# A change to a kernel

A Trainium2 kernel in raw Bass. Each change is traced through the code before it is run; then its result is given, and at the end why.

## The inputs

From the reference program:

~~~python
kernel_name = 'mk_macaron_d2_jaxref_r8_bc55f7'
~~~

The reference program's inputs, by name, type and shape:

~~~text
L0_attn_x: float32 [8, 512, 128]
L0_attn_Wq: float32 [1024, 128]
L0_attn_Wk: float32 [1024, 128]
L0_attn_Wv: float32 [1024, 128]
L0_attn_Wo: float32 [128, 1024]
L0_attn_bo: float32 [128]
L0_ffn_w_gate: float32 [352, 128]
L0_ffn_w_up: float32 [352, 128]
L0_ffn_w_down: float32 [128, 352]
L1_attn_w_qkv: float32 [6, 128, 384]
L1_attn_w_out: float32 [6, 128, 128]
L1_attn_b_out: float32 [6, 128]
L1_attn_gamma: float32 [6, 128]
L1_attn_beta: float32 [6, 128]
L1_ffn_Wg: float32 [8, 128]
L1_ffn_W1: float32 [8, 256, 128]
L1_ffn_W2: float32 [8, 256, 128]
L1_ffn_W3: float32 [8, 128, 256]
~~~

## The kernel

This version passes the check below. Parts that the changes do not touch are left out, as marked.

~~~python
from contextlib import ExitStack
import concourse.bass as bass
from concourse import mybir
F32 = mybir.dt.float32
I32 = mybir.dt.int32
F16 = mybir.dt.float16
ALU = mybir.AluOpType
ACT = mybir.ActivationFunctionType
AX = mybir.AxisListType
ds = bass.ds
P = 128
NB = 8
TPB = 4
SEQ = TPB * P
NT = NB * TPB
HEADS, DH = 16, 64
PAIRS = HEADS // 2
UPP = 2 * TPB
INTER = 352
INTER_PAD = 384
BLK = 16
E = 8
EH = 256
DEPTH = 6
LN_EPS = 1e-5
SM_EPS = 1e-10
W_ATTN = 64.0
W_MOE = 256.0
EXP_MASK = 0x7F800000
RSQRT_SEED = float(0x5F3759DF)
ROUND_TO_HALF = 1.5 * 2.0 ** 22
class Chain:
    def __init__(self, eng, sem, base=0):
        self.eng, self.sem, self.base, self.n = eng, sem, base, 0
    def link(self, ins):
        self.n += 1
        ins.then_inc(self.sem, 1)
        self.eng.wait_ge(self.sem, self.base + self.n)
LN_LINKS = 15
FP4_LINKS = 8
def ln_stats(nc, ch, src, w):
    v, n = nc.vector, src.shape[1]
    for t in range(n):
# ... lines 44 to 49 left out
    ch.link(v.scalar_tensor_tensor(out=s, in0=even[:, :, 2], scalar=P * LN_EPS, in1=odd[:, :, 2], op0=ALU.add, op1=ALU.add))
    v.tensor_scalar(mean, mean, 0.5, None, ALU.mult)
    ch.link(v.scalar_tensor_tensor(out=gap, in0=gap, scalar=0.25, in1=gap, op0=ALU.mult, op1=ALU.mult))
    ch.link(v.scalar_tensor_tensor(out=var, in0=s, scalar=1.0 / P, in1=gap, op0=ALU.mult, op1=ALU.add))
    ch.link(v.tensor_scalar(y.bitcast(I32), var.bitcast(I32), -0.5, RSQRT_SEED, ALU.mult, ALU.add))
    for _ in range(3):
        ch.link(v.tensor_tensor(s, y, y, ALU.mult))
        ch.link(v.scalar_tensor_tensor(out=s, in0=s, scalar=-0.5, in1=var, op0=ALU.mult, op1=ALU.mult))
        ch.link(v.scalar_tensor_tensor(out=y, in0=s, scalar=1.5, in1=y, op0=ALU.add, op1=ALU.mult))
def ln_apply(nc, src, dst, w, first=0):
    for t in range(src.shape[1]):
        c = slice(first + t, first + t + 1)
        last = nc.vector.tensor_scalar(dst[:, t, :], src[:, t, :], w["mean"][:, c], w["rstd"][:, c], ALU.subtract, ALU.mult)
    return last
def layer_norm(nc, ch, src, dst, w):
    ln_stats(nc, ch, src, w)
    ch.link(ln_apply(nc, src, dst, w))
def fp4_grid(nc, ch, src, q, scale, w):
    n = src.shape[1]
    nb = n // BLK
    amax, rs = w["amax"][:, 0:nb], w["rscale"][:, 0:nb]
    y, m = w["ratio"][:, 0:n], w["magic"][:, 0:n]
    blk = lambda a: a.rearrange("p (b k) -> p b k", k=BLK)
    wide = lambda a: a.unsqueeze(2).to_broadcast([P, nb, BLK])
    ch.link(nc.vector.tensor_reduce(amax, blk(src), AX.X, ALU.max, apply_absolute_value=True))
    ch.link(nc.vector.tensor_scalar(scale, amax, 1.0 / 6.0, 1e-12, ALU.mult, ALU.max))
    ch.link(nc.vector.reciprocal(rs, scale))
    ch.link(nc.vector.tensor_tensor(blk(y), blk(src), wide(rs), ALU.mult))
    ch.link(nc.vector.tensor_scalar(m.bitcast(I32), y.bitcast(I32), EXP_MASK, None, ALU.bitwise_and))
    ch.link(nc.vector.tensor_scalar(m, m, 1.0, ROUND_TO_HALF, ALU.max, ALU.mult))
    ch.link(nc.vector.tensor_tensor(y, y, m, ALU.add))
    ch.link(nc.vector.tensor_tensor(q, y, m, ALU.subtract))
def fp4_rescale(nc, q, scale, dst):
    nb = q.shape[1] // BLK
    return nc.gpsimd.tensor_tensor(dst.rearrange("p (b k) -> p b k", k=BLK), q.rearrange("p (b k) -> p b k", k=BLK),
                                   scale.unsqueeze(2).to_broadcast([P, nb, BLK]), ALU.mult)
def ln_scratch(sb, tag, n=TPB):
    return {"stats": sb(f"{tag}_stats", [P, n, 6]), **{x: sb(f"{tag}_{x}", [P, n]) for x in ("mean", "gap", "var", "rstd", "tmp")}}
class Scope:
    def __init__(self, nc, ctx, tag):
        self.nc, self.ctx, self.tag = nc, ctx, tag
    def sb(self, name, shape, dt=F32):
        return self.ctx.enter_context(self.nc.sbuf_tensor(f"{self.tag}_{name}", shape, dt))
    def bank(self, name, n=1):
        shape = [P, 512] if n == 1 else [P, n, 512]
        return self.ctx.enter_context(self.nc.psum_tensor(f"{self.tag}_{name}", shape, F32))
    def sem(self, name):
        return self.ctx.enter_context(self.nc.semaphore(f"{self.tag}_{name}"))
def load_stage(nc, mem, dram):
    with ExitStack() as ctx:
# ... lines 100 to 108 left out
        zeroed, loaded, chain, q_done, dq_done, turned = (
            s.sem(n) for n in ("zeroed", "loaded", "chain", "q_done", "dq_done", "turned"))
        REST = INTER - 2 * P
        with nc.Block() as block:
            @block.sync
            def _(sp):
                sp.wait_ge(zeroed, 2)
                for i, name in enumerate(("w_gate", "w_up")):
                    dst = wgu[:, i * INTER_PAD:(i + 1) * INTER_PAD].rearrange("p (j k) -> p j k", k=P)
                    sp.dma_start(dst[:, 0:2, :], dram[name][0:2 * P, :].rearrange("(j p) k -> p j k", p=P)).then_inc(loaded, 16)
                    sp.dma_start(dst[0:REST, 2, :], dram[name][2 * P:INTER, :]).then_inc(loaded, 16)
                sp.dma_start(wd[:], dram["w_down"]).then_inc(loaded, 16)
                x_tiles = dram["x"].rearrange("b (q p) d -> p (b q) d", p=P)
                for b in range(NB):
                    sp.dma_start(mem["x"][:, b * TPB:(b + 1) * TPB, :], x_tiles[:, b * TPB:(b + 1) * TPB, :])\
                      .then_inc(mem["x_loaded"], 16)
                for i, name in enumerate(("wqT", "wkT", "wvT")):
                    sp.dma_start(mem["w_attn"][:, i, :], dram[name]).then_inc(mem["attn_w_loaded"], 16)
                sp.dma_start(mem["woT"][:], dram["woT"].rearrange("(g k) n -> k g n", k=P)).then_inc(mem["attn_w_loaded"], 16)
                sp.dma_start(mem["bo"][:], dram["bo"].to_broadcast([P, P])).then_inc(mem["attn_w_loaded"], 16)
            @block.scalar
            def _(act):
                act.dma_start(mem["w12T"][:, :, 0:EH], dram["w1T"]).then_inc(mem["moe_w_loaded"], 16)
                act.dma_start(mem["w12T"][:, :, EH:2 * EH], dram["w2T"]).then_inc(mem["moe_w_loaded"], 16)
                act.dma_start(mem["w3T"][:], dram["w3T"].rearrange("e (j p) d -> p e j d", p=P)).then_inc(mem["moe_w_loaded"], 16)
                act.dma_start(mem["wgT"][:], dram["wgT"]).then_inc(mem["moe_w_loaded"], 16)
                act.dma_start(mem["wqkv"][:], dram["w_qkv"].rearrange("l d n -> d l n")).then_inc(mem["l1_w_loaded"], 16)
                act.dma_start(mem["wv1T"][:], dram["wv1T"].rearrange("l c d -> c l d")).then_inc(mem["l1_w_loaded"], 16)
                act.dma_start(mem["wout"][:], dram["w_out"].rearrange("l c j -> c l j")).then_inc(mem["l1_w_loaded"], 16)
                act.dma_start(mem["gammaT"][:], dram["gammaT"]).then_inc(mem["l1_w_loaded"], 16)
                act.dma_start(mem["betaT"][:], dram["betaT"]).then_inc(mem["l1_w_loaded"], 16)
                act.dma_start(mem["boutb"][:], dram["b_out"].to_broadcast([P, DEPTH, P])).then_inc(mem["l1_w_loaded"], 16)
                act.wait_ge(turned, 3)
                nc.scalar.copy(mem["wguT"][:, 0:INTER], banks[0][:, 0:INTER])
                nc.scalar.copy(mem["wguT"][:, INTER:2 * INTER], banks[1][:, 0:INTER])
                nc.scalar.copy(mem["wdT"][:], banks[2][:, 0:INTER_PAD])
            @block.gpsimd
            def _(pool):
                ident = mem["ident"]
                nc.gpsimd.memset(ident[:], 0.0).then_inc(dq_done, 1)
                pool.wait_ge(dq_done, 1)
                nc.gpsimd.affine_select(out=ident[:], in_=ident[:], compare_op=ALU.not_equal, fill=1.0, base=0,
                                        pattern=[[-1, P]], channel_multiplier=1)
                nc.gpsimd.memset(dq_d[:, INTER:INTER_PAD], 0.0)
                pool.wait_ge(q_done, 1)
                fp4_rescale(nc, q_gu[:], sc_gu[:], dq_gu[:])
                pool.wait_ge(q_done, 2)
                fp4_rescale(nc, q_d[:], sc_d[:], dq_d[:, 0:INTER]).then_inc(dq_done, 1)
            @block.vector
            def _(dve):
                for i in range(2):
                    last = nc.vector.memset(wgu[96:P, i * INTER_PAD + 2 * P:(i + 1) * INTER_PAD], 0.0).then_inc(zeroed, 1)
                for e in range(E):
                    nc.vector.memset(mem["rank"][:, e:e + 1], float(E - e))
                dve.wait_ge(loaded, 80)
                ch = Chain(dve, chain)
                fp4_grid(nc, ch, wgu[:], q_gu[:], sc_gu[:], w)
                nc.vector.sem_inc(q_done, 1)
                fp4_grid(nc, ch, wd[:], q_d[:], sc_d[:], w)
                nc.vector.sem_inc(q_done, 1)
                dve.wait_ge(mem["x_loaded"], 16 * NB)
            @block.tensor
            def _(pe):
                pe.wait_ge(dq_done, 2)
                for i, src in enumerate((dq_gu[:, 0:INTER_PAD], dq_gu[:, INTER_PAD:], dq_d[:])):
                    for j in range(3):
                        last = nc.tensor.transpose(banks[i][:, j * P:(j + 1) * P], src[:, j * P:(j + 1) * P], mem["ident"][:])
                    last.then_inc(turned, 1)
def ffn_stage(nc, mem, tag):
    UT = 2
    UPG = 4
    GT = UT * UPG
    UNITS = NT // UT
    with ExitStack() as ctx:
        s = Scope(nc, ctx, tag)
        lnw = ln_scratch(s.sb, "ln", GT)
        w = {"amax": s.sb("amax", [P, GT * P // BLK]), "rscale": s.sb("rscale", [P, GT * P // BLK]),
             "ratio": s.sb("ratio", [P, GT * P]), "magic": s.sb("magic", [P, GT * P])}
        xn = s.sb("xn", [P, GT, P])
        xg = s.sb("xg", [P, GT * P])
        xsc = s.sb("xsc", [P, GT * P // BLK])
        xq = s.sb("xq", [P, GT * P])
        xqT = [s.sb(f"xqT{i}", [P, GT * P]) for i in range(2)]
        silu, h = (s.sb(n, [P, UT, INTER]) for n in ("silu", "h"))
        hg = [s.sb(f"hg{i}", [P, UT * INTER]) for i in range(2)]
        hsc = [s.sb(f"hsc{i}", [P, UT * INTER // BLK]) for i in range(2)]
        hq = [s.sb(f"hq{i}", [P, UT, INTER_PAD]) for i in range(2)]
        hqT = [s.sb(f"hqT{i}", [P, UT, INTER_PAD]) for i in range(2)]
        gate, up, turn_h = (s.bank(n, UT) for n in ("gate", "up", "turn_h"))
        turn_x, down = s.bank("turn_x"), s.bank("down")
        (chain, xg_done, xq_done, x_turned, xqT_ready, gu_done, silu_done, h_done, hg_done, hq_done, h_turned,
         hqT_ready, down_done, added, padded) = (s.sem(n) for n in (
             "chain", "xg_done", "xq_done", "x_turned", "xqT_ready", "gu_done", "silu_done", "h_done", "hg_done",
             "hq_done", "h_turned", "hqT_ready", "down_done", "added", "padded"))
        X_LINKS = LN_LINKS + FP4_LINKS
        LINKS = X_LINKS + UPG * (1 + FP4_LINKS)
        HALF = GT * P // 2
        with nc.Block() as block:
            @block.vector
            def _(dve):
                def x_part(g, ch):
                    layer_norm(nc, ch, mem["x"][:, ds(g * GT, GT), :], xn[:], lnw)
                    if not isinstance(g, int):
                        dve.wait_ge(xq_done, g)
                    fp4_grid(nc, ch, xn[:].rearrange("p t d -> p (t d)"), xg[:], xsc[:], w)
                    nc.vector.sem_inc(xg_done, 1)
                def add(n):
                    dve.wait_ge(down_done, n + 1)
                    xt = mem["x"][:, ds(((n + UNITS - 1) & (UNITS - 1)) * UT, UT), :]
                    nc.vector.scalar_tensor_tensor(out=xt, in0=down[:, 0:UT * P].rearrange("p (t d) -> p t d", d=P), scalar=0.5,
                                                   in1=xt, op0=ALU.mult, op1=ALU.add).then_inc(added, 1)
                pre = Chain(dve, chain)
                x_part(0, pre)
                with dve.Fori(0, NT // GT // 2) as gg:
                    for k in range(2):
                        g = gg * 2 + k
                        ch = Chain(dve, chain, g * LINKS + pre.n)
                        for v in range(UPG):
                            n = g * UPG + v
                            i = v % 2
                            dve.wait_ge(silu_done, n + 1)
                            ch.link(nc.vector.tensor_tensor(h[:], silu[:], up[:, :, 0:INTER], ALU.mult))
                            nc.vector.sem_inc(h_done, 1)
                            fp4_grid(nc, ch, h[:].rearrange("p t i -> p (t i)"), hg[i][:], hsc[i][:], w)
                            nc.vector.sem_inc(hg_done, 1)
                            if v == 0:
                                x_part((g + 1) & (NT // GT - 1) if k else g + 1, ch)
                            add(n)
                        assert ch.n == LINKS
                add(UNITS)
            @block.gpsimd
            def _(pool):
                nc.gpsimd.memset(hq[0][:, :, INTER:INTER_PAD], 0.0).then_inc(padded, 1)
                nc.gpsimd.memset(hq[1][:], 0.0).then_inc(hq_done, 1)
                def x_part(g):
                    pool.wait_ge(xg_done, g + 1)
                    if not isinstance(g, int):
                        pool.wait_ge(x_turned, 2 * g)
                    fp4_rescale(nc, xg[:], xsc[:], xq[:]).then_inc(xq_done, 1)
                x_part(0)
                with pool.Fori(0, NT // GT // 2) as gg:
                    for k in range(2):
                        g = gg * 2 + k
                        for v in range(UPG):
                            pool.wait_ge(hg_done, g * UPG + v + 1)
                            i = v % 2
                            blocks = "p (t b k) -> p t b k"
                            nc.gpsimd.tensor_tensor(
                                hq[i][:, :, 0:INTER].rearrange("p t (b k) -> p t b k", k=BLK),
                                hg[i][:].rearrange(blocks, t=UT, k=BLK),
                                hsc[i][:].rearrange("p (t b) -> p t b", t=UT).unsqueeze(3)
                                .to_broadcast([P, UT, INTER // BLK, BLK]), ALU.mult).then_inc(hq_done, 1)
                            if v == 0:
                                x_part(g + 1)
            @block.scalar
            def _(act):
                def silu_gate(n):
                    act.wait_ge(gu_done, n + 1)
                    nc.scalar.activation(silu[:], gate[:, :, 0:INTER], ACT.Silu).then_inc(silu_done, 1)
                def h_out(n, v):
                    act.wait_ge(h_turned, n + 1)
                    nc.scalar.copy(hqT[(v + 1) % 2][:], turn_h[:, :, 0:INTER_PAD]).then_inc(hqT_ready, 1)
                def x_out(g, k):
                    for j in range(2):
                        act.wait_ge(x_turned, 2 * g + j + 1)
                        nc.scalar.copy(xqT[k][:, j * HALF:(j + 1) * HALF], turn_x[:]).then_inc(xqT_ready, 1)
                x_out(0, 0)
                silu_gate(0)
                with act.Fori(0, NT // GT // 2) as gg:
                    for k in range(2):
                        g = gg * 2 + k
                        for v in range(UPG):
                            n = g * UPG + v
                            act.wait_ge(h_done, n + 1)
                            silu_gate(n + 1)
                            h_out(n, v)
                            if v == 1:
                                x_out(g + 1, 1 - k)
                h_out(UNITS, UPG)
            @block.tensor
            def _(pe):
                def gate_up(v, k):
                    for t in range(UT):
                        lhs = xqT[k][:, (v * UT + t) * P:(v * UT + t + 1) * P]
                        nc.tensor.matmul(gate[:, t, 0:INTER], lhs, mem["wguT"][:, 0:INTER], start=True, stop=True)
                        last = nc.tensor.matmul(up[:, t, 0:INTER], lhs, mem["wguT"][:, INTER:2 * INTER], start=True, stop=True)
                    last.then_inc(gu_done, 1)
                def turn(g):
                    pe.wait_ge(xq_done, g + 1)
                    for j in range(2):
                        if j or not isinstance(g, int):
                            pe.wait_ge(xqT_ready, 2 * g + j)
                        for t in range(GT // 2):
                            c = j * HALF + t * P
                            last = nc.tensor.transpose(turn_x[:, t * P:(t + 1) * P], xq[:, c:c + P], mem["ident"][:])
                        last.then_inc(x_turned, 1)
                def way_down(n, v):
                    i = (v + 1) % 2
                    pe.wait_ge(hq_done, n + 1)
                    for t in range(UT):
                        for j in range(3):
                            last = nc.tensor.transpose(turn_h[:, t, j * P:(j + 1) * P], hq[i][:, t, j * P:(j + 1) * P],
                                                       mem["ident"][:])
                    last.then_inc(h_turned, 1)
                    pe.wait_ge(hqT_ready, n + 1)
                    pe.wait_ge(added, n)
                    for t in range(UT):
                        for j in range(3):
                            last = nc.tensor.matmul(down[:, t * P:(t + 1) * P], hqT[i][:, t, j * P:(j + 1) * P],
                                                    mem["wdT"][:, j * P:(j + 1) * P], start=(j == 0), stop=(j == 2))
                    last.then_inc(down_done, 1)
                pe.wait_ge(padded, 1)
                turn(0)
                pe.wait_ge(xqT_ready, 2)
                gate_up(0, 0)
                with pe.Fori(0, NT // GT // 2) as gg:
                    for k in range(2):
                        g = gg * 2 + k
                        for v in range(UPG):
                            n = g * UPG + v
                            pe.wait_ge(h_done, n + 1)
                            if v == UPG - 1:
                                pe.wait_ge(xqT_ready, 2 * g + 4)
                            gate_up((v + 1) % UPG, k if v < UPG - 1 else 1 - k)
                            way_down(n, v)
                            if v == 1:
                                turn(g + 1)
                way_down(UNITS, UPG)
def norm_stage(nc, mem, tag, gating, splits, w_loaded=None):
    with ExitStack() as ctx:
        s = Scope(nc, ctx, tag)
        lnw = ln_scratch(s.sb, "ln")
        xn = [s.sb(f"xn{i}", [P, TPB, P]) for i in range(2)]
        turned = [s.bank(f"turned{i}") for i in range(2)]
        chain, xn_done, t_done, x_hi, x_lo, w_scaled, w_hi = (
            s.sem(n) for n in ("chain", "xn_done", "t_done", "x_hi", "x_lo", "w_scaled", "w_hi"))
# ... lines 345 to 351 left out
        with nc.Block() as block:
            @block.vector
            def _(dve):
                with dve.Fori(0, NB // 2) as g:
                    for k in range(2):
                        b = g * 2 + k
                        ch = Chain(dve, chain, b * LN_LINKS)
                        dve.wait_ge(t_done, b + 1)
                        layer_norm(nc, ch, mem["x"][:, ds(b * TPB, TPB), :], xn[k][:], lnw)
                        nc.vector.sem_inc(xn_done, 1)
                if not gating:
                    return
                ch = Chain(dve, chain, NB * LN_LINKS)
                bc = lambda a: a.unsqueeze(2).to_broadcast(wide)
                rank = mem["rank"][:].unsqueeze(1).to_broadcast(wide)
                v = nc.vector
                dve.wait_ge(l_out, NB)
                def pick(src, value, onehot):
                    ch.link(v.tensor_reduce(value[:], src[:], AX.X, ALU.max))
                    ch.link(v.tensor_tensor(onehot[:], src[:], bc(value[:]), ALU.is_equal))
                    ch.link(v.tensor_tensor(key[:], onehot[:], rank, ALU.mult))
                    ch.link(v.tensor_reduce(k1[:], key[:], AX.X, ALU.max))
                    ch.link(v.tensor_tensor(onehot[:], key[:], bc(k1[:]), ALU.is_equal))
                pick(logits, v1, is1)
                ch.link(v.scalar_tensor_tensor(out=rest[:], in0=is1[:], scalar=-3e38, in1=logits[:], op0=ALU.mult, op1=ALU.add))
                pick(rest, v2, is2)
                v.tensor_tensor(v2[:], v2[:], v1[:], ALU.subtract).then_inc(gap_done, 1)
                dve.wait_ge(ex_done, 1)
                ch.link(v.tensor_scalar(p1[:], ex[:], 1.0, None, ALU.add))
                ch.link(v.reciprocal(p1[:], p1[:]))
                ch.link(v.scalar_tensor_tensor(out=p2[:], in0=ex[:], scalar=0.5, in1=p1[:], op0=ALU.mult, op1=ALU.mult))
                ch.link(v.tensor_scalar(p1[:], p1[:], 0.5, None, ALU.mult))
                ch.link(v.tensor_tensor(is1[:], is1[:], bc(p1[:]), ALU.mult))
                ch.link(v.tensor_tensor(is2[:], is2[:], bc(p2[:]), ALU.mult))
                ch.link(v.tensor_tensor(mem["we"][:], is1[:], is2[:], ALU.add))
            @block.scalar
            def _(act):
                if splits:
                    act.wait_ge(*w_loaded)
                for src, hi, lo, scale in splits:
                    nc.scalar.mul(src, src, scale).then_inc(w_scaled, 1)
                for i, (src, hi, lo, scale) in enumerate(splits):
                    act.wait_ge(w_scaled, i + 1)
                    nc.scalar.copy(hi, src).then_inc(w_hi, 1)
                with act.Fori(0, NB // 2) as g:
                    for k in range(2):
                        b = g * 2 + k
                        act.wait_ge(t_done, b + 3)
                        act.wait_ge(x_lo, b + 1)
                        nc.scalar.copy(xTb[k][:], turned[k][:])
                        nc.scalar.copy(mem["xT"][:, 0, ds(b * SEQ, SEQ)], turned[k][:]).then_inc(x_hi, 1)
                        if gating:
                            act.wait_ge(l_done, b + 1)
                            nc.scalar.copy(logits[:, ds(b * TPB, TPB), :],
                                           logit_bank[k][:, 0:TPB * E].rearrange("p (t e) -> p t e", e=E)).then_inc(l_out, 1)
                if gating:
                    act.wait_ge(gap_done, 1)
                    nc.scalar.activation(ex[:], v2[:], ACT.Exp).then_inc(ex_done, 1)
            @block.gpsimd
            def _(pool):
                for i, (src, hi, lo, scale) in enumerate(splits):
                    pool.wait_ge(w_hi, i + 1)
                    nc.gpsimd.tensor_tensor(lo, src, hi, ALU.subtract)
                nc.gpsimd.sem_inc(x_lo, 2)
                with pool.Fori(0, NB // 2) as g:
                    for k in range(2):
                        b = g * 2 + k
                        pool.wait_ge(x_hi, b + 3)
                        cols = ds(b * SEQ, SEQ)
                        nc.gpsimd.tensor_tensor(mem["xT"][:, 1, cols], xTb[k][:], mem["xT"][:, 0, cols], ALU.subtract)\
                          .then_inc(x_lo, 1)
            @block.tensor
            def _(pe):
                nc.tensor.sem_inc(t_done, 2)
                nc.tensor.sem_inc(x_hi, 2)
                if gating:
                    pe.wait_ge(mem["moe_w_loaded"], 64)
                with pe.Fori(0, NB // 2) as g:
                    for k in range(2):
                        b = g * 2 + k
                        pe.wait_ge(xn_done, b + 1)
                        pe.wait_ge(x_hi, b + 1)
                        for t in range(TPB):
                            last = nc.tensor.transpose(turned[k][:, t * P:(t + 1) * P], xn[k][:, t, :], mem["ident"][:])
                        last.then_inc(t_done, 1)
                        if gating:
                            pe.wait_ge(x_hi, b + 3)
                            for t in range(TPB):
                                last = nc.tensor.matmul(logit_bank[k][:, t * E:(t + 1) * E], xTb[k][:, t * P:(t + 1) * P],
                                                        mem["wgT"][:], start=True, stop=True)
                            last.then_inc(l_done, 1)
def attn_stage(nc, mem, tag):
    with ExitStack() as ctx:
# ... lines 445 to 457 left out
        turn = [s.bank(f"turn{i}") for i in range(2)]
# ... lines 459 to 461 left out
         hi_done, lo_done, stacked, v_out, pv_done, pv_out, out_done, biased, x_added, pool_turn) = (s.sem(n) for n in (
             "zeroed", "x_copied", "s_done", "max_done", "exp_done", "chain", "rinv_done", "pn_done", "t_done", "t_out_act",
             "t_out_dve", "proj_done", "hi_done", "lo_done", "stacked", "v_out", "pv_done", "pv_out", "out_done", "biased",
             "x_added", "pool_turn"))
        UPB = PAIRS * UPP
        LOOK = 3
        BY_ACT, BY_DVE = (0, 3, 6), (1, 2, 4, 5, 7)
        halves = (slice(0, DH), slice(DH, P))
        XY = [(0, 0), (0, 1), (1, 0)]
        def turned_out(engine, copy, n, p, i):
            engine.wait_ge(t_done, n + 1)
            head, qt = divmod(i, TPB)
            copy(pT[p % 2][:, head, :, qt * P:(qt + 1) * P], turn[i % 2][:].rearrange("p (t q) -> p t q", q=P))\
                .then_inc(t_out_act if i in BY_ACT else t_out_dve, 1)
        with nc.Block() as block:
            @block.gpsimd
            def _(pool):
                def normalise(n, i):
                    pool.wait_ge(rinv_done, n + 1)
                    if not isinstance(n, int):
                        pool.wait_ge(t_done, n - 1)
                        nc.gpsimd.sem_inc(pool_turn, 1)
                    nc.gpsimd.tensor_scalar(pn[i % 2][:], ee[i % 2][:], rinv[:, i % 4:i % 4 + 1], 1.0, ALU.mult, ALU.mult)\
                      .then_inc(pn_done, 1)
                def low(g, which):
                    pool.wait_ge(hi_done, 2 * g + 1 + which)
                    nc.gpsimd.sem_inc(pool_turn, 1)
                    nc.gpsimd.tensor_tensor(part[which][:, 1, :], whole[which][:], part[which][:, 0, :], ALU.subtract).then_inc(lo_done, 1)
                nc.gpsimd.memset(vv[3][:], 0.0).then_inc(zeroed, 1)
                nc.gpsimd.sem_inc(biased, 1)
                low(0, 0)
                low(0, 1)
                nc.gpsimd.memset(pT[1][:], 0.0).then_inc(zeroed, 1)
                normalise(0, 0)
                normalise(1, 1)
                with pool.Fori(0, NB) as b:
                    for p in range(PAIRS):
                        g = b * PAIRS + p
                        for i in range(UPP):
                            u = p * UPP + i
                            normalise(b * UPB + u + 2, u + 2)
                            if i == 0:
                                low(g + 1, 0)
                            if i == 1:
                                low(g + 1, 1)
                            if p == 3 and i == 6:
                                pool.wait_ge(x_added, b + 1)
                                nc.gpsimd.sem_inc(pool_turn, 1)
                                xt = mem["x"][:, ds(b * TPB, TPB), :]
                                nc.gpsimd.tensor_tensor(xt, xt, mem["bo"][:].unsqueeze(1).to_broadcast([P, TPB, P]), ALU.add)\
                                  .then_inc(biased, 1)
            @block.vector
            def _(dve):
# ... lines 515 to 518 left out
                def inv_sum(n, i):
                    dve.wait_ge(exp_done, n + 1)
                    c = slice(i % 4, i % 4 + 1)
                    nc.vector.tensor_scalar(esum[:, c], esum[:, c], SM_EPS, None, ALU.add).then_inc(chain, 1)
                    dve.wait_ge(chain, n + 1)
                    nc.vector.reciprocal(rinv[:, c], esum[:, c]).then_inc(rinv_done, 1)
                def stack_q(g, pair):
# ... lines 526 to 539 left out
                def add_x(n, b):
                    dve.wait_ge(out_done, n)
                    dve.wait_ge(biased, n)
                    xt = mem["x"][:, ds(b * TPB, TPB), :]
                    nc.vector.tensor_tensor(xt, out[:].rearrange("p (t d) -> p t d", d=P), xt, ALU.add).then_inc(x_added, 1)
                nc.vector.tensor_copy(xb[:], mem["xT"][:, :, 0:SEQ]).then_inc(x_copied, 1)
                nc.vector.memset(oT[0][:], 0.0).then_inc(zeroed, 1)
# ... lines 547 to 556 left out
                with dve.Fori(0, NB) as b:
                    for p in range(PAIRS):
                        g = b * PAIRS + p
                        for i in range(UPP):
                            u = p * UPP + i
                            n = b * UPB + u
                            neg_max(n + LOOK, u + LOOK)
                            inv_sum(n + 2, u + 2)
                            if i in BY_DVE:
                                turned_out(dve, nc.vector.tensor_copy, n, p, i)
                            if i == 2:
                                stack_q(g + 1, p + 1)
                            if i == 3:
                                stack_k(g + 1, p + 1)
                            if i == 6 and p == PAIRS - 2:
                                dve.wait_ge(proj_done, 3 * g + 6)
                                nc.vector.tensor_copy(xb[:], mem["xT"][:, :, ds(((b + 1) & (NB - 1)) * SEQ, SEQ)])\
                                  .then_inc(x_copied, 1)
                            if i == 0 and p == 2:
# ... lines 576 to 580 left out
            def _(act):
                def exp(n, i):
                    act.wait_ge(max_done, n + 1)
                    if i >= 2:
                        act.wait_ge(pn_done, n - 1)
                    c = slice(i % 4, i % 4 + 1)
                    nc.scalar.activation(ee[i % 2][:], score[i % 2][:], ACT.Exp, bias=nmax[:, c], accum_out=esum[:, c])\
                      .then_inc(exp_done, 1)
                def high(g, which, bank):
                    act.wait_ge(proj_done, 3 * g + 1 + which)
                    scale = (DH ** -0.5 / W_ATTN, 1.0 / W_ATTN)[which]
                    nc.scalar.mul(whole[which][:], bank[:], scale)
                    nc.scalar.mul(part[which][:, 0, :], bank[:], scale).then_inc(hi_done, 1)
                def values_in(g, pair):
                    act.wait_ge(proj_done, 3 * g + 3)
                    nc.scalar.mul(vv[pair % 4][:].rearrange("p t d -> p (t d)"), proj[(3 * pair + 2) % 2][:], 1.0 / W_ATTN)\
                      .then_inc(v_out, 1)
                nc.scalar.sem_inc(t_out_act, 1)
                high(0, 0, proj[0])
                high(0, 1, proj[1])
                values_in(0, 0)
                for i in range(LOOK):
                    exp(i, i)
                with act.Fori(0, NB) as b:
                    for p in range(PAIRS):
                        g = b * PAIRS + p
                        for i in range(UPP):
                            u = p * UPP + i
                            n = b * UPB + u
                            exp(n + LOOK, u + LOOK)
                            if i in BY_ACT:
                                turned_out(act, nc.scalar.copy, n, p, i)
                            if i == 0:
                                high(g + 1, 0, proj[(3 * p + 3) % 2])
                            if i == 1:
                                high(g + 1, 1, proj[(3 * p + 4) % 2])
                            if i == 4:
                                values_in(g + 1, p + 1)
            @block.tensor
            def _(pe):
# ... lines 621 to 663 left out
                def turn_bank_free(g, i):
                    ahead, j = (0, i - 2) if i >= 2 else (len(BY_ACT), i - 2 + UPP)
                    if j in BY_ACT:
                        pe.wait_ge(t_out_act, len(BY_ACT) * g + 2 + BY_ACT.index(j) - (len(BY_ACT) if i < 2 else 0))
                    else:
                        pe.wait_ge(t_out_dve, len(BY_DVE) * g + 2 + BY_DVE.index(j) - (len(BY_DVE) if i < 2 else 0))
                def pair_turned(g):
                    pe.wait_ge(t_out_act, len(BY_ACT) * g + 1)
                    pe.wait_ge(t_out_dve, len(BY_DVE) * g + 1)
                VALUES = {1: (0,), 2: (1, 2), 4: (3, 4), 6: (5, 6), 7: (7,)}
                pe.wait_ge(x_copied, 1)
# ... lines 675 to 720 left out
def moe_stage(nc, mem, tag):
    with ExitStack() as ctx:
        s = Scope(nc, ctx, tag)
        silu = [s.sb(f"silu{i}", [P, SEQ]) for i in range(2)]
# ... lines 725 to 728 left out
        hid_done, silu_done, g_done, y_done, added = (s.sem(n) for n in ("hid_done", "silu_done", "g_done", "y_done", "added"))
        HALVES = EH // P
        UNITS = E * HALVES
        with nc.Block() as block:
            @block.vector
            def _(dve):
                def gated(n, u):
                    dve.wait_ge(silu_done, n + 1)
                    nc.vector.scalar_tensor_tensor(out=gT[u % 4][:], in0=h2[u % 2][:], scalar=1.0 / W_MOE, in1=silu[u % 2][:],
                                                   op0=ALU.mult, op1=ALU.mult).then_inc(g_done, 1)
                nc.vector.sem_inc(added, 2)
                gated(0, 0)
                with dve.Fori(0, NB) as b:
                    for u in range(UNITS):
                        e, j = divmod(u, HALVES)
                        gated(b * UNITS + u + 1, u + 1)
                        if j == HALVES - 1:
                            dve.wait_ge(y_done, b * E + e + 1)
                            dve.wait_ge(added, b * E + e + 2)
                            for t in range(TPB):
                                xt = mem["x"][:, ds(b * TPB + t, 1), :]
                                last = nc.vector.scalar_tensor_tensor(
                                    out=xt, in0=y[e % 2][:, t * P:(t + 1) * P].unsqueeze(1),
                                    scalar=mem["we"][:, ds(b * TPB + t, 1), e], in1=xt, op0=ALU.mult, op1=ALU.add)
                            last.then_inc(added, 1)
            @block.scalar
            def _(act):
                def silu_half(n, u):
                    act.wait_ge(hid_done, n + 1)
                    nc.scalar.activation(silu[u % 2][:], h1[u % 2][:], ACT.Silu, scale=1.0 / W_MOE).then_inc(silu_done, 1)
                silu_half(0, 0)
                silu_half(1, 1)
                with act.Fori(0, NB) as b:
                    for u in range(UNITS):
                        silu_half(b * UNITS + u + 2, u + 2)
            @block.tensor
            def _(pe):
                def hidden(b, u):
                    e, j = divmod(u % UNITS, HALVES)
                    for bank, first in ((h1[u % 2], j * P), (h2[u % 2], EH + j * P)):
                        for i, (w_part, x_part) in enumerate(((0, 0), (0, 1), (1, 0))):
                            last = nc.tensor.matmul(bank[:], mem["w12_16"][:, w_part, e, first:first + P],
                                                    mem["xT"][:, x_part, ds(b * SEQ, SEQ)], start=(i == 0), stop=(i == 2))
                    last.then_inc(hid_done, 1)
                hidden(0, 0)
                hidden(0, 1)
                with pe.Fori(0, NB) as b:
                    for u in range(UNITS):
                        e, j = divmod(u, HALVES)
                        pe.wait_ge(g_done, b * UNITS + u + 1)
                        hidden(b if u < UNITS - 2 else (b + 1) & (NB - 1), u + 2)
                        if j == 0:
                            pe.wait_ge(added, b * E + e + 1)
                        for t in range(TPB):
                            last = nc.tensor.matmul(y[e % 2][:, t * P:(t + 1) * P], gT[u % 4][:, t * P:(t + 1) * P],
                                                    mem["w3T"][:, e, j, :], start=(j == 0 and t == 0),
                                                    stop=(j == HALVES - 1), skip_group_check=True)
                        if j == HALVES - 1:
                            last.then_inc(y_done, 1)
def linear_attn_stage(nc, mem, tag):
    with ExitStack() as ctx:
        s_ = Scope(nc, ctx, tag)
        STEPS = DEPTH * NB
        lnw = ln_scratch(s_.sb, "ln", 2 * TPB)
        ya = s_.sb("y", [P, NT, P])
        xn = [s_.sb(f"xn{i}", [P, TPB, P]) for i in range(4)]
# ... lines 795 to 810 left out
        SLOTS = range(-1, STEPS + 3)
# ... lines 812 to 862 left out
            def _(pool):
                pool.wait_ge(mem["l1_w_loaded"], 16 * 6)
                for s in range(STEPS):
                    pool.wait_ge(xn_done, s + 1)
                    yb = ya[:, batch(s), :]
                    nc.gpsimd.tensor_tensor(yb, yb, mem["boutb"][:, s // NB, :].unsqueeze(1).to_broadcast([P, TPB, P]), ALU.add)\
                      .then_inc(biased, 1)
            @block.scalar
            def _(act):
                act.wait_ge(mem["l1_w_loaded"], 16 * 6)
                for s in SLOTS:
                    if live(s - 3):
                        act.wait_ge(g_done, s - 2)
                        nc.scalar.copy(gs[:], gf[:, 0:P]).then_inc(gs_done, 1)
                    if live(s + 1):
                        l = (s + 1) // NB
                        act.wait_ge(th_done, s + 2)
                        nc.scalar.activation(hT[(s + 1) % 6][:], th[:], ACT.Identity, bias=mem["betaT"][:, l:l + 1],
                                             scale=mem["gammaT"][:, l:l + 1]).then_inc(hT_done, 1)
                    if live(s - 3):
                        act.wait_ge(f_done, s - 2)
                        nc.scalar.copy(fs[:], gf[:, 0:P]).then_inc(fs_done, 1)
                    if live(s - 1):
                        act.wait_ge(et_done, s)
                        act.wait_ge(inv_done, s)
                        for t in range(TPB):
                            last = nc.scalar.mul(eqT[(s - 1) % 2][:, tiles[t]], etb[:, tiles[t]], kinv[:, (s - 1) % 4, t:t + 1])
                        last.then_inc(eqT_done, 1)
                    if live(s):
                        act.wait_ge(qmax_done, s + 1)
                        nc.scalar.activation(eq[s % 2][:], qb[s % 2][:], ACT.Exp, bias=qmax[:, s % 4:s % 4 + 1],
                                             accum_out=qsum[:, s % 4:s % 4 + 1]).then_inc(eq_done, 1)
                        act.wait_ge(kmax_done, s + 1)
                        for t in range(TPB):
                            last = nc.scalar.activation(ek[s % 3][:, t, :], kb[:, tiles[t]], ACT.Exp, bias=kmax[:, s % 4, t:t + 1],
                                                        accum_out=ksum[:, s % 4, t:t + 1])
                        last.then_inc(ek_done, 1)
# ... lines 900 to 956 left out
            def _(sp):
                for b in range(NB):
                    sp.dma_start(out_tiles[:, b * TPB:(b + 1) * TPB, :], mem["x"][:, b * TPB:(b + 1) * TPB, :]).then_inc(stored, 16)
                for name, loads in (("attn_w_loaded", 5), ("moe_w_loaded", 4), ("l1_w_loaded", 6)):
                    sp.wait_ge(mem[name], 16 * loads)
                sp.wait_ge(stored, 16 * NB)
# ... lines 963 to 965 left out
        mem = {
            "x": s.sb("x", [P, NT, P]), "xT": s.sb("xT", [P, 2, NT * P], F16), "ident": s.sb("ident", [P, P]),
            "rank": s.sb("rank", [P, E]),
            "wguT": s.sb("wguT", [P, 2 * INTER]), "wdT": s.sb("wdT", [P, INTER_PAD]),
            "w_attn": s.sb("w_attn", [P, 3, HEADS * DH]), "w_attn16": s.sb("w_attn16", [P, 3, 2, HEADS * DH], F16),
            "woT": s.sb("woT", [P, PAIRS, P]), "bo": s.sb("bo", [P, P]),
# ... lines 972 to 991 left out
STAGES = ("load", "ffn0", "norm0", "attn", "ffn1", "norm1", "moe0", "lin", "norm2", "moe1", "store")
# ... lines 993 to 1006 left out
def kernel(**inputs):
# ... lines 1008 to 1011 left out
    dram = {n: nc.dram_tensor(f"in_{n}", a.shape, mybir.dt.from_np(a.dtype), kind="ExternalInput").ap()
            for n, a in arrays.items()}
    out = nc.dram_tensor("out_x", arrays["x"].shape, F32, kind="ExternalOutput").ap()
# ... lines 1015 to 1018 left out
~~~

## The check

Each version is built for the chip and then run in the instruction-level simulator with its race detector on. The run must end, and the outputs must be finite and agree with the reference within bounds. A version can fail by a data race, a semaphore race, a deadlock, NaN or inf, wrong values, a read of memory that it has not written, or a refusal by the build. The simulator fills memory that was never written with NaN and refuses most reads of bytes that still belong to an earlier tile.

## Change 1, to the kernel above

~~~diff
--- before.py
+++ after.py
@@ -181,7 +181,7 @@
     UNITS = NT // UT
     with ExitStack() as ctx:
         s = Scope(nc, ctx, tag)
-        lnw = ln_scratch(s.sb, "ln", GT)
+        lnw, lnw_rest = ln_scratch(s.sb, "ln", GT), ln_scratch(s.sb, "ln_rest", NT - GT)
         w = {"amax": s.sb("amax", [P, GT * P // BLK]), "rscale": s.sb("rscale", [P, GT * P // BLK]),
              "ratio": s.sb("ratio", [P, GT * P]), "magic": s.sb("magic", [P, GT * P])}
         xn = s.sb("xn", [P, GT, P])
@@ -200,91 +200,90 @@
          hqT_ready, down_done, added, padded) = (s.sem(n) for n in (
              "chain", "xg_done", "xq_done", "x_turned", "xqT_ready", "gu_done", "silu_done", "h_done", "hg_done",
              "hq_done", "h_turned", "hqT_ready", "down_done", "added", "padded"))
-        X_LINKS = LN_LINKS + FP4_LINKS
-        LINKS = X_LINKS + UPG * (1 + FP4_LINKS)
+        GROUPS = NT // GT
         HALF = GT * P // 2
         with nc.Block() as block:
             @block.vector
             def _(dve):
                 def x_part(g, ch):
-                    layer_norm(nc, ch, mem["x"][:, ds(g * GT, GT), :], xn[:], lnw)
-                    if not isinstance(g, int):
+                    xt = mem["x"][:, g * GT:(g + 1) * GT, :]
+                    if g == 0:
+                        layer_norm(nc, ch, xt, xn[:], lnw)
+                    else:
+                        ch.link(ln_apply(nc, xt, xn[:], lnw_rest, (g - 1) * GT))
                         dve.wait_ge(xq_done, g)
                     fp4_grid(nc, ch, xn[:].rearrange("p t d -> p (t d)"), xg[:], xsc[:], w)
                     nc.vector.sem_inc(xg_done, 1)
                 def add(n):
-                    dve.wait_ge(down_done, n + 1)
-                    xt = mem["x"][:, ds(((n + UNITS - 1) & (UNITS - 1)) * UT, UT), :]
+                    dve.wait_ge(down_done, n)
+                    xt = mem["x"][:, (n - 1) * UT:n * UT, :]
                     nc.vector.scalar_tensor_tensor(out=xt, in0=down[:, 0:UT * P].rearrange("p (t d) -> p t d", d=P), scalar=0.5,
                                                    in1=xt, op0=ALU.mult, op1=ALU.add).then_inc(added, 1)
-                pre = Chain(dve, chain)
-                x_part(0, pre)
-                with dve.Fori(0, NT // GT // 2) as gg:
-                    for k in range(2):
-                        g = gg * 2 + k
-                        ch = Chain(dve, chain, g * LINKS + pre.n)
-                        for v in range(UPG):
-                            n = g * UPG + v
-                            i = v % 2
-                            dve.wait_ge(silu_done, n + 1)
-                            ch.link(nc.vector.tensor_tensor(h[:], silu[:], up[:, :, 0:INTER], ALU.mult))
-                            nc.vector.sem_inc(h_done, 1)
-                            fp4_grid(nc, ch, h[:].rearrange("p t i -> p (t i)"), hg[i][:], hsc[i][:], w)
-                            nc.vector.sem_inc(hg_done, 1)
-                            if v == 0:
-                                x_part((g + 1) & (NT // GT - 1) if k else g + 1, ch)
+                ch = Chain(dve, chain)
+                x_part(0, ch)
+                ln_stats(nc, ch, mem["x"][:, GT:NT, :], lnw_rest)
+                for g in range(GROUPS):
+                    for v in range(UPG):
+                        n = g * UPG + v
+                        i = v % 2
+                        dve.wait_ge(silu_done, n + 1)
+                        ch.link(nc.vector.tensor_tensor(h[:], silu[:], up[:, :, 0:INTER], ALU.mult))
+                        nc.vector.sem_inc(h_done, 1)
+                        if n >= 2:
+                            dve.wait_ge(hq_done, n - 1)
+                        fp4_grid(nc, ch, h[:].rearrange("p t i -> p (t i)"), hg[i][:], hsc[i][:], w)
+                        nc.vector.sem_inc(hg_done, 1)
+                        if v == 0 and g + 1 < GROUPS:
+                            x_part(g + 1, ch)
+                        if n:
                             add(n)
-                        assert ch.n == LINKS
                 add(UNITS)
             @block.gpsimd
             def _(pool):
                 nc.gpsimd.memset(hq[0][:, :, INTER:INTER_PAD], 0.0).then_inc(padded, 1)
-                nc.gpsimd.memset(hq[1][:], 0.0).then_inc(hq_done, 1)
+                nc.gpsimd.memset(hq[1][:, :, INTER:INTER_PAD], 0.0).then_inc(padded, 1)
                 def x_part(g):
                     pool.wait_ge(xg_done, g + 1)
-                    if not isinstance(g, int):
+                    if g:
                         pool.wait_ge(x_turned, 2 * g)
                     fp4_rescale(nc, xg[:], xsc[:], xq[:]).then_inc(xq_done, 1)
                 x_part(0)
-                with pool.Fori(0, NT // GT // 2) as gg:
-                    for k in range(2):
-                        g = gg * 2 + k
-                        for v in range(UPG):
-                            pool.wait_ge(hg_done, g * UPG + v + 1)
-                            i = v % 2
-                            blocks = "p (t b k) -> p t b k"
-                            nc.gpsimd.tensor_tensor(
-                                hq[i][:, :, 0:INTER].rearrange("p t (b k) -> p t b k", k=BLK),
-                                hg[i][:].rearrange(blocks, t=UT, k=BLK),
-                                hsc[i][:].rearrange("p (t b) -> p t b", t=UT).unsqueeze(3)
-                                .to_broadcast([P, UT, INTER // BLK, BLK]), ALU.mult).then_inc(hq_done, 1)
-                            if v == 0:
-                                x_part(g + 1)
+                for n in range(UNITS):
+                    i = n % 2
+                    pool.wait_ge(hg_done, n + 1)
+                    if n >= 2:
+                        pool.wait_ge(h_turned, n - 1)
+                    nc.gpsimd.tensor_tensor(
+                        hq[i][:, :, 0:INTER].rearrange("p t (b k) -> p t b k", k=BLK),
+                        hg[i][:].rearrange("p (t b k) -> p t b k", t=UT, k=BLK),
+                        hsc[i][:].rearrange("p (t b) -> p t b", t=UT).unsqueeze(3)
+                        .to_broadcast([P, UT, INTER // BLK, BLK]), ALU.mult).then_inc(hq_done, 1)
+                    if n % UPG == 0 and n + UPG < UNITS:
+                        x_part(n // UPG + 1)
             @block.scalar
             def _(act):
                 def silu_gate(n):
                     act.wait_ge(gu_done, n + 1)
                     nc.scalar.activation(silu[:], gate[:, :, 0:INTER], ACT.Silu).then_inc(silu_done, 1)
-                def h_out(n, v):
+                def h_out(n):
                     act.wait_ge(h_turned, n + 1)
-                    nc.scalar.copy(hqT[(v + 1) % 2][:], turn_h[:, :, 0:INTER_PAD]).then_inc(hqT_ready, 1)
+                    nc.scalar.copy(hqT[n % 2][:], turn_h[:, :, 0:INTER_PAD]).then_inc(hqT_ready, 1)
                 def x_out(g, k):
                     for j in range(2):
                         act.wait_ge(x_turned, 2 * g + j + 1)
                         nc.scalar.copy(xqT[k][:, j * HALF:(j + 1) * HALF], turn_x[:]).then_inc(xqT_ready, 1)
                 x_out(0, 0)
                 silu_gate(0)
-                with act.Fori(0, NT // GT // 2) as gg:
-                    for k in range(2):
-                        g = gg * 2 + k
-                        for v in range(UPG):
-                            n = g * UPG + v
-                            act.wait_ge(h_done, n + 1)
-                            silu_gate(n + 1)
-                            h_out(n, v)
-                            if v == 1:
-                                x_out(g + 1, 1 - k)
-                h_out(UNITS, UPG)
+                for n in range(UNITS):
+                    if n + 1 < UNITS:
+                        act.wait_ge(h_done, n + 1)
+                        silu_gate(n + 1)
+                    if n:
+                        h_out(n - 1)
+                    g = n // UPG
+                    if n % UPG == 1 and g + 1 < GROUPS:
+                        x_out(g + 1, (g + 1) % 2)
+                h_out(UNITS - 1)
             @block.tensor
             def _(pe):
                 def gate_up(v, k):
@@ -296,44 +295,46 @@
                 def turn(g):
                     pe.wait_ge(xq_done, g + 1)
                     for j in range(2):
-                        if j or not isinstance(g, int):
+                        if j or g:
                             pe.wait_ge(xqT_ready, 2 * g + j)
                         for t in range(GT // 2):
                             c = j * HALF + t * P
                             last = nc.tensor.transpose(turn_x[:, t * P:(t + 1) * P], xq[:, c:c + P], mem["ident"][:])
                         last.then_inc(x_turned, 1)
-                def way_down(n, v):
-                    i = (v + 1) % 2
+                def way_down(n):
+                    i = n % 2
                     pe.wait_ge(hq_done, n + 1)
+                    if n:
+                        pe.wait_ge(hqT_ready, n)
                     for t in range(UT):
                         for j in range(3):
                             last = nc.tensor.transpose(turn_h[:, t, j * P:(j + 1) * P], hq[i][:, t, j * P:(j + 1) * P],
                                                        mem["ident"][:])
                     last.then_inc(h_turned, 1)
                     pe.wait_ge(hqT_ready, n + 1)
-                    pe.wait_ge(added, n)
+                    if n:
+                        pe.wait_ge(added, n)
                     for t in range(UT):
                         for j in range(3):
                             last = nc.tensor.matmul(down[:, t * P:(t + 1) * P], hqT[i][:, t, j * P:(j + 1) * P],
                                                     mem["wdT"][:, j * P:(j + 1) * P], start=(j == 0), stop=(j == 2))
                     last.then_inc(down_done, 1)
-                pe.wait_ge(padded, 1)
+                pe.wait_ge(padded, 2)
                 turn(0)
                 pe.wait_ge(xqT_ready, 2)
                 gate_up(0, 0)
-                with pe.Fori(0, NT // GT // 2) as gg:
-                    for k in range(2):
-                        g = gg * 2 + k
-                        for v in range(UPG):
-                            n = g * UPG + v
-                            pe.wait_ge(h_done, n + 1)
-                            if v == UPG - 1:
-                                pe.wait_ge(xqT_ready, 2 * g + 4)
-                            gate_up((v + 1) % UPG, k if v < UPG - 1 else 1 - k)
-                            way_down(n, v)
-                            if v == 1:
-                                turn(g + 1)
-                way_down(UNITS, UPG)
+                for n in range(UNITS):
+                    g, v = divmod(n, UPG)
+                    if n + 1 < UNITS:
+                        pe.wait_ge(h_done, n + 1)
+                        if v == UPG - 1:
+                            pe.wait_ge(xqT_ready, 2 * g + 4)
+                        gate_up((v + 1) % UPG, (n + 1) // UPG % 2)
+                    if n:
+                        way_down(n - 1)
+                    if v == 1 and g + 1 < GROUPS:
+                        turn(g + 1)
+                way_down(UNITS - 1)
 def norm_stage(nc, mem, tag, gating, splits, w_loaded=None):
     with ExitStack() as ctx:
         s = Scope(nc, ctx, tag)
@@ -465,7 +466,8 @@
              "x_added", "pool_turn"))
         UPB = PAIRS * UPP
         LOOK = 3
-        BY_ACT, BY_DVE = (0, 3, 6), (1, 2, 4, 5, 7)
+        BY_ACT, BY_DVE = (3, 5, 7), (0, 1, 2, 4, 6)
+        LOW, STACK = (1, 2), (2, 3)
         halves = (slice(0, DH), slice(DH, P))
         XY = [(0, 0), (0, 1), (1, 0)]
         def turned_out(engine, copy, n, p, i):
@@ -499,11 +501,11 @@
                         g = b * PAIRS + p
                         for i in range(UPP):
                             u = p * UPP + i
+                            if i == LOW[0]:
+                                low(g + 1, 0)
+                            if i == LOW[1]:
+                                low(g + 1, 1)
                             normalise(b * UPB + u + 2, u + 2)
-                            if i == 0:
-                                low(g + 1, 0)
-                            if i == 1:
-                                low(g + 1, 1)
                             if p == 3 and i == 6:
                                 pool.wait_ge(x_added, b + 1)
                                 nc.gpsimd.sem_inc(pool_turn, 1)
@@ -564,9 +566,9 @@
                             inv_sum(n + 2, u + 2)
                             if i in BY_DVE:
                                 turned_out(dve, nc.vector.tensor_copy, n, p, i)
-                            if i == 2:
+                            if i == STACK[0]:
                                 stack_q(g + 1, p + 1)
-                            if i == 3:
+                            if i == STACK[1]:
                                 stack_k(g + 1, p + 1)
                             if i == 6 and p == PAIRS - 2:
                                 dve.wait_ge(proj_done, 3 * g + 6)
~~~

### Trace

1. The hunks, in order.
 - ffn_stage scratch: adds `lnw_rest`, an `ln_scratch` of NT - GT = 24 tiles.
 - ffn vector: unrolled over 4 groups of 4 units. Statistics of tiles 8..31 are taken up front, `add(n)` now serves unit n-1 and skips n = 0, and a `hq_done` wait is added.
 - ffn gpsimd: both pad memsets count on `padded`, `hq_done` loses its extra increment, and an `h_turned` wait is added.
 - ffn scalar and tensor: `h_out` and `way_down` are re-indexed from n with a dummy unit 0 to real units 0..15; `padded` is awaited at 2; a `hqT_ready` wait is added.
 - attn: `BY_ACT` becomes (3, 5, 7), `BY_DVE` becomes (0, 1, 2, 4, 6); `LOW` = (1, 2) with `low` moved ahead of `normalise`; `STACK` = (2, 3).

2. New scratch. Stats take 24*6*4 = 576 bytes and five [P, 24] fp32 tensors take 480, about 1 KiB per partition. The growth is small and the total cannot be formed, since part of `mem` is left out. Names: `ln_stats(nc, ch, mem["x"][:, GT:NT, :], lnw_rest)` has n = 24, matching the widths. Lines 44 to 49 of `ln_stats` are left out, but the function is driven by `src.shape[1]` and `w`.

3. Do the rest statistics exist before use and describe unmodified x? `x_part(0, ch)` and `ln_stats(...)` both precede the loop, and every later Chain link waits for completion. `ln_apply(nc, xt, xn[:], lnw_rest, (g - 1) * GT)` uses columns 0..7 for g=1 and 16..23 for g=3, which are tiles 8..15 and 24..31. Group g+1 is applied at n = 4g, before `add(4g)`, which changes only tiles up to 8g-1. So group g+1 is still original. The unlinked scaling of `mean` has thirteen or so linked Vector instructions behind it before `ln_apply`, each with its wait. Closed.

4. Chain arithmetic. One Chain with base 0 runs through the whole block, so `self.n` always equals the increments issued. The total is 23 + 14 + 16*9 + 3*9 = 208, below the 259 of the earlier version (4*59 + 23). The removed assertion has no user left.

5. xn, xg, xq reuse. `ln_apply` overwrites xn after the prior `fp4_grid` read, which was linked. xg and xsc are written after `dve.wait_ge(xq_done, g)`, so Pool has finished group g-1. Pool writes xq after `pool.wait_ge(x_turned, 2 * g)`, meaning both halves of all earlier groups are transposed. turn_x at group g half 0 waits `xqT_ready` 2g, half 1 waits 2g+1. For g=1 these are 2 and 3, met by `x_out(0,0)` and the first half of `x_out(1,1)`. Ordered.

6. xqT halves. Units 0..3 must use xqT[0]. The prologue uses 0; at n=0,1,2 `(n + 1) // UPG % 2` is 0; at n=3 it is 1, after `xqT_ready` 4, and `x_out(1, 1)` filled index 1. At n=11: group 3, index 1, wait 2*2+4 = 8, and x_out(3,1) makes it 8. Is xqT[0] overwritten early by x_out(2,0) at n=5? It waits for x_turned 5, from transposes issued behind the gate_up of units 1..6 on TensorE, whose matmuls complete in program order. Group 0's readers are finished.

7. h, hg, hq, turn_h, hqT. hq_done is now n+1 after unit n. DVE at n waits `hq_done, n - 1`, so Pool has consumed hg[i] and hsc[i] of unit n-2. Pool at n waits `h_turned, n - 1`, so unit n-2 of hq[i] is transposed. `way_down(n)` waits `hq_done, n + 1`, exact without the old extra increment. Pads: two increments on `padded`, and PE waits 2 before anything. turn_h for unit n is written after `hqT_ready, n`, when unit n-1 was copied. hqT[n % 2] is rewritten after `h_turned, n + 1`, transposes that follow the down matmuls of n-2 and n-1 in PE order. All indices agree: `h_out(n)` writes n%2 and `way_down(n)` reads n%2.

8. down and x. `way_down(n)` increments down_done to n+1; `add(n)` waits n and updates tiles (n-1)*2 to 2n, unit n-1. `way_down(n)` waits `added, n`, so down from n-1 was read. Last: `add(UNITS)` waits 16, tiles 30..31. Sixteen adds for sixteen units, with no dummy.

9. Does the ffn stop anywhere? Trip n=0: DVE forms h after silu_done 1, posts hg_done 1, then x_part(1) waits xq_done 1 (done), posts xg_done 2. Pool rescales unit 0, then group 1 (x_turned 2 met). PE gate_up(1) after h_done 1, no way_down. Trip n=1: DVE posts h_done 2 and hg_done 2, then waits down_done 1. PE runs gate_up(2), way_down(0), whose hqT_ready 1 comes from ACT's `h_out(0)` after silu_gate(2), which needs gu_done 3 just issued. PE then turns group 1, ACT `x_out(1,1)` answers half by half. Trip n=4: DVE needs hq_done 3, Pool's unit 2 needs h_turned 1, given at PE n=1. Pool's x_part(2) needs x_turned 4, given at PE n=1. Trip n=15: PE does way_down(14) and (15); ACT does h_out(14) and (15). It drains.

10. gate, up, silu. gate_up(n+1) waits h_done n+1, hence silu of n and its product with up are complete. silu is rewritten after the same count. No bank is shared between a writer and a live reader.

11. attn Pool hunk: is the order changed? Before: normalise(8g+2), low(0), normalise(8g+3), low(1), normalise(8g+4). After: slot 0 normalise(8g+2); slot 1 low(0), normalise(8g+3); slot 2 low(1), normalise(8g+4). The stream is identical. `STACK` repeats the old 2 and 3, so that hunk changes nothing.

12. attn turn split. The eight indices are covered once each, counts remain 3 and 5, so `pair_turned(g)` values 3g+1 and 5g+1 hold. `turn_bank_free`: i=0 has j=6, DVE index 4, 5g+2+4-5 = 5g+1; i=1 has j=7, ACT index 2, 3g+1; i=2 waits dve 5g+2; i=5 waits act 3g+2; i=6 waits dve 5g+5; i=7 waits act 3g+3. With the initial one on each count, each names exactly unit i-2 of the same bank. At g=0 both first waits are 1, as before; ACT's `sem_inc(t_out_act, 1)` is printed, and the Vector one lies in left-out lines but the same value was needed before by `t_out_dve`.

13. Can moving unit 0 to DVE or unit 7 to ACT close a cycle? Unit 7 on ACT follows exp(n+3), which needs max_done n+4 from the start of DVE's slot and pn_done n+2 from Pool's previous slot. Unit 0 on DVE waits t_done n+1, resting on pn and the bank of n-2, all from earlier slots. The work DVE has behind it in slot 0 (`add_x` and any `values_out` call) is partly left out, as is PE's slot order; a PE wait on that work before its transposes cannot be excluded from print. High on ACT at slots 0 and 1 merely comes sooner. The pT buffer alternates by pair, and its writers follow t_done from PE's in-order stream.

14. Weighing. No printed line yields a fault. The riskiest new access is Pool's write of hq[i], closed by `pool.wait_ge(h_turned, n - 1)`; beside it stands DVE's rewrite of hg[i], closed by `dve.wait_ge(hq_done, n - 1)`. The residual risk is the unseen slot-0 order in attn. The forecast is a pass.

Verdict before the run: it passes the check (chance of passing: 84 in 100).

### Result

The version passed the check.

## Why change 1 passed

A near version deadlocked:

~~~text
DeadlockException: Deadlock detected!
simulate(): machine quiescent with 46 timeline(s) still parked — deadlock:
  core 0 I-1311: parked on SemWait { wait: SyncWait { sync_type: semaphore, id: 97, ant_name: Some("barrier_Pool_Activation_PE_DVE_SP_release"), wait_mode: sem_ge_imm, wait_value: Some(1), wait_reg: None }, receive_overhead_ns: 0 }
  core 0 I-366: parked on SemWait { wait: SyncWait { sync_type: semaphore, id: 122, ant_name: Some("f0_down_done"), wait_mode: sem_ge_imm, wait_value: Some(1), wait_reg: None }, receive_overhead_ns: 7 }
[cut]
~~~

From that version to this one:

~~~diff
--- before.py
+++ after.py
@@ -333,5 +333,5 @@
                     if n:
                         way_down(n - 1)
-                    if v == 0 and g + 1 < GROUPS:
+                    if v == 1 and g + 1 < GROUPS:
                         turn(g + 1)
                 way_down(UNITS - 1)
~~~

The tightest place is `turn(g + 1)` on TensorE. Its second half waits for an answer from ScalarE: `pe.wait_ge(xqT_ready, 2 * g + j)` is 3 for group 1, and `x_out(1, 1)` supplies that increment only at ScalarE's trip n=1, behind `silu_gate(2)`. That call waits for `gu_done` 3, which `gate_up(2)` posts at TensorE's trip n=1. With `if v == 1 and g + 1 < GROUPS:`, trip n=1 issues `gate_up(2)`, then `way_down(0)`, then `turn(1)`, so every increment comes from work already issued.

The near version calls `turn(1)` at trip n=0, after `gate_up(1)` and before `gate_up(2)`. TensorE then waits for `xqT_ready` 3 and ScalarE for `gu_done` 3: a cycle. `way_down(0)` is never issued, so VectorE stays at `add(1)`, whose `dve.wait_ge(down_done, n)` is the printed wait on `f0_down_done` for 1. The message names this victim. The TensorE and ScalarE waits of the cycle are not in the uncut lines, but the code fixes them.

The rule comes from the code: each engine's stream runs in program order, so a wait must not stand before the work that leads to its increment. The printed wait agrees.

On a chip. No chip run of this version is shown, and a pass in the simulator leaves that open.

The trace in hindsight. The forecast was right. Step 9 decided it: it followed trips n=0 and n=1 across the engines and noted that "PE then turns group 1, ACT `x_out(1,1)` answers half by half", after `gate_up(2)`. Step 14 named `hq[i]` as the riskiest access and did not name the place of `turn`.

Step 3 is false in "thirteen or so linked Vector instructions": for `lnw_rest`, 21 links stand between the scaling of `mean` and the first `ln_apply` (12 in `ln_stats`, 1 for h, 8 in `fp4_grid`). Its conclusion holds.

Step 13 rested on left-out lines for the slot-0 order in attn; the pass settles that doubt for the simulator. Steps 2, 3 and 12 also touched left-out lines.

To carry over. When loops are unrolled and a unit is shifted across engines, check each step that waits for an answer halfway: the other engine's earlier work in its own stream must depend only on work already issued before that step.
